# A change to a kernel

A Trainium2 kernel in raw Bass. Each change is traced through the code before it is run; then its result is given, and at the end why.

## The inputs

From the reference program:

~~~python
kernel_name = 'mk_decoder_postln_d1_seqx_r4_bf3e67'
~~~

The reference program's inputs, by name, type and shape:

~~~text
x: float32 [32, 256, 256]
fside_BxSxS_0: float32 [32, 256, 256]
ctx_1024: float32 [32, 77, 256]
mask_Bx16xSxS_bk1: bool [32, 16, 256, 256]
L0_attn_Wqkv: float32 [768, 256]
L0_attn_Wproj: float32 [256, 256]
L0_attn_bproj: float32 [256]
L0_xattn_Wq: float32 [1024, 256]
L0_xattn_bq: float32 [1024]
L0_xattn_Wk: float32 [1024, 256]
L0_xattn_bk: float32 [1024]
L0_xattn_Wgk: float32 [1024, 256]
L0_xattn_bgk: float32 [1024]
L0_xattn_Wv: float32 [1024, 256]
L0_xattn_bv: float32 [1024]
L0_xattn_Wgv: float32 [1024, 256]
L0_xattn_bgv: float32 [1024]
L0_xattn_Wo: float32 [256, 1024]
L0_xattn_bo: float32 [256]
L0_ffn_gate_weight: float32 [8, 256]
L0_ffn_ln_gamma: float32 [256]
L0_ffn_ln_beta: float32 [256]
L0_ffn_wi: float32 [8, 256, 1024]
L0_ffn_wo: float32 [8, 1024, 256]
L0_ffn_conf_w1: float32 [128, 256]
L0_ffn_conf_b1: float32 [128]
L0_ffn_conf_w2: float32 [1, 128]
L0_ffn_conf_b2: float32 [1]
L0_ffn_comp_w: float32 [1, 256]
L0_ffn_comp_b: float32 [1]
~~~

## The kernel

This version passes the check below. Parts that the changes do not touch are left out, as marked.

~~~python
from contextlib import ExitStack
from dataclasses import dataclass
import concourse.bass as bass
from concourse import mybir
ALU = mybir.AluOpType
ACT = mybir.ActivationFunctionType
AX = mybir.AxisListType
F32 = mybir.dt.float32
BF16 = mybir.dt.bfloat16
U8 = mybir.dt.uint8
F32R = mybir.dt.float32r
I32 = mybir.dt.int32
U32 = mybir.dt.uint32
P = 128
B, S, C = 32, 256, 256
TT = S // P
KC = C // P
LD = 16
HP = P // LD
# ... lines 20 to 24 left out
KT_TILES = (P, P, G)
PW = 3 * P
STEPS = XH * TT
E, I = 8, 1024
# ... lines 29 to 35 stand in the diff
SCALE = DK ** -0.5
NL = LD * HP + HP
RING = 2
OUTS = 4
VOUTS = 2
# ... lines 41 to 47 stand in the diff
    wproj: object
    wq: object
# ... lines 50 to 64 left out
def wait(eng, sem, value):
    if not isinstance(value, int) or value > 0:
        eng.wait_ge(sem, value)
def stand(eng, sem):
    eng.sem_inc(sem, 1)
def chain(eng, sem, b, per_batch):
    done = [0]
    def link(ins):
        done[0] += 1
        assert done[0] <= per_batch
        ins.then_inc(sem, 1)
        eng.wait_ge(sem, b * per_batch + done[0])
    return link, done
def decoder_kernel(nc, io):
# ... lines 79 to 93 stand in the diff
            def split(name, shape):
                return sb(name + "_hi", shape, F32R), sb(name + "_lo", shape, F32R)
            def sems(name, n):
                return [w.enter_context(nc.semaphore(f"{name}{i}")) for i in range(n)]
            weights = Weights(
                wqkv=split("wqkv", [P, KC, 3 * C]), wproj=sb("wproj", [P, KC, C]), wq=split("wq", [P, KC, XF]),
                wk=split("wk", [P, KC, XF]), wv=split("wv", [P, KC, XF]), wo=split("wo", [P, PAIRS, C]),
                wgate=sb("wgate", [P, KC, E]), col_bias=sb("col_bias", [P, 3, PAIRS]),
# ... lines 102 to 111 stand in the diff
            return ctx.enter_context(nc.sbuf_tensor(name, shape, dt))
        def split(name, shape):
            return sb(name + "_hi", shape, F32R), sb(name + "_lo", shape, F32R)
        def sem(name):
            return ctx.enter_context(nc.semaphore(name))
# ... lines 117 to 136 left out
        block = ctx.enter_context(nc.Block())
# ... lines 138 to 246 left out
            def store(n):
                g, j = divmod(n, PAIRS)
                c0, size = GROUPS[g]
                act.wait_ge(gk_ready, n + 1)
                act.dma_start(gk_dram[j][:, c0:c0 + size], weights.gk_out[:, n % OUTS, 0:size]
                              ).then_inc(weights.gk_stored[n % OUTS], 16)
# ... lines 253 to 300 left out
        def _(pool):
            for g, (c0, size) in enumerate(GROUPS):
                pool.wait_ge(ctx_loaded[g % 2], 16 * KC * (g // 2 + 1))
                if g >= 2:
                    pool.wait_ge(gk_full, PAIRS * (g - 1))
                    pool.wait_ge(gv_full, PAIRS // 2 * (g - 1))
                stand(pool, p_stood)
                src = ctx_in[:, g % 2, :, 0:size]
                hi, lo = (h[:, :, 0:size] for h in ctx_t[g % 2])
# ... lines 310 to 316 stand in the diff
        def split(name, shape):
            return sb(name + "_hi", shape, F32R), sb(name + "_lo", shape, F32R)
        def sem(name):
            return ctx.enter_context(nc.semaphore(name))
        def bank(name):
            return ctx.enter_context(nc.psum_tensor(name, [P, 512], F32))
        ident = consts[:, 0:P]
        before = consts[:, P:2 * P]
# ... lines 325 to 328 left out
        wgate, col_bias, row_bias = weights.wgate, weights.col_bias, weights.row_bias
# ... lines 330 to 360 left out
        prob_t = sb("prob_t", [P, 2, 3, S])
        o_t = split("o_t", [P, S])
        z2 = z
        stats = sb("stats", [P, TT, 6])
# ... lines 365 to 377 stand in the diff
        top_f = sb("top_f", [P, TT])
        rel = sb("rel", [P, TT, E])
        e_rel = sb("e_rel", [P, TT, E])
        e_sum = sb("e_sum", [P, TT])
        p_top = sb("p_top", [P, TT])
        onehot = sb("onehot", [P, TT, E])
# ... lines 384 to 390 stand in the diff
        score = [bank(f"score{i}") for i in range(4)]
# ... lines 392 to 397 left out
        mask_loaded = [sem(f"mask_loaded{i}") for i in range(2)]
# ... lines 399 to 405 stand in the diff
        exp_ready, feature_ready, lin_kv_ready = sem("exp_ready"), sem("feature_ready"), sem("lin_kv_ready")
# ... lines 407 to 417 left out
        out_full, o_rounded, o_ready = sem("out_full"), sem("o_rounded"), sem("o_ready")
        o_proj_full, o_proj_free = sem("o_proj_full"), sem("o_proj_free")
        var_ready, rstd_ready, x2_ready = sem("var_ready"), sem("rstd_ready"), sem("x2_ready")
        r_var_ready, r_rstd_ready = sem("r_var_ready"), sem("r_rstd_ready")
        normed_ready, affine_half, tok_ready = sem("normed_ready"), sem("affine_half"), sem("tok_ready")
        tok_t_full, tok_t_ready = sem("tok_t_full"), sem("tok_t_ready")
# ... lines 424 to 430 stand in the diff
        ZEROED = E * CAP // (P * TT)
        def flat(t):
            return t[:, :, :].rearrange("p a b -> p (a b)")
        def plain(t):
            return t.bitcast(F32)
        def periods(eng, period, first=1):
# ... lines 437 to 443 left out
        def _(sp):
# ... lines 445 to 448 left out
            def load_x(b):
                wait(sp, z_ready, b)
                stand(sp, sp_stood)
                sp.dma_start(x_in[:, :, :], batch_of(io["x"], b)).then_inc(x_loaded, 16)
            def load_f_t(b):
                wait(sp, f_split, b)
                stand(sp, sp_stood)
                sp.dma_start(f_t_in[:, :, :], batch_of(io["f_t"], b)[:, :, 0:S]).then_inc(f_t_loaded, 16)
            def load_mask(b, u):
                wait(sp, mask_ready, PAIRS * b + 2 * u - 2)
                stand(sp, sp_stood)
                n = STEPS // 4
# ... lines 461 to 469 stand in the diff
                sp.dma_start(k_s[:, j % RING, S:NK], gk_dram[j][:, bass.ds(b * G, G)]).then_inc(gk_loaded[j % RING], 16)
            def load_grid_values(b, i):
                wait(sp, out_full, PAIRS * b - (0 if i else PAIRS // 2))
                stand(sp, sp_stood)
                cols = slice(i * 512, i * 512 + 512)
                sp.dma_start(v_s[0:G, 2, cols], gv_dram[bass.ds(b * G, G), cols]).then_inc(gv_loaded[i], 16)
            def period(p):
                attend, front, route = parts(p)
# ... lines 478 to 482 left out
                if attend:
                    load_mask(p, 2)
                    load_grid_keys(p, 2)
                    load_grid_values(p, 1)
# ... lines 487 to 495 stand in the diff
                if attend:
# ... lines 497 to 502 stand in the diff
                    load_mask(p + 1, 1)
# ... lines 504 to 512 stand in the diff
            for i in range(OUTS):
                sp.wait_ge(weights.gk_stored[i], 16 * len(range(i, n_gk, OUTS)))
            for i in range(VOUTS):
                sp.wait_ge(weights.gv_stored[i], 16 * len(range(i, n_gv, VOUTS)))
            load_x(0)
# ... lines 518 to 524 stand in the diff
            def multiply(out, lhs, rhs, tiles, first=True, last=True, **how):
# ... lines 526 to 530 left out
                for k in range(tiles):
                    for i, (x, y) in enumerate(terms):
                        at = k * len(terms) + i
# ... lines 534 to 539 left out
            def transposed(ps, src):
                blocks = [(k, t) for k in range(KC) for t in range(TT)]
                for n, (k, t) in enumerate(blocks):
                    mm = pe.transpose(ps[:, n * P:n * P + P], src[:, t, k * P:k * P + P], ident)
                return mm
            def clear(p, j, k):
                attend, front, route = parts(p)
# ... lines 547 to 635 left out
            def others(p, j):
# ... lines 637 to 645 left out
                if j == 2 and front:
# ... lines 647 to 649 left out
                    ps = fill(p, j, 3)
# ... lines 651 to 656 left out
                if j == 3:
                    if front:
                        pe.wait_ge(feature_ready, 4 * n + 4)
                        pe.wait_ge(lin_kv_ready, n + 1)
                        for t in range(TT):
                            ps = fill(p, j, 1 + t)
# ... lines 663 to 666 left out
                if j == 4:
                    if attend:
                        values(p, 3, fill(p, j, 2))
                    if front:
                        ps = fill(p, j, 1)
                        pe.wait_ge(lin_a_ready, TT * n + TT)
                        transposed(ps, lin_a).then_inc(lin_t_full, 1)
# ... lines 674 to 680 stand in the diff
                        pe.wait_ge(lin_at_ready, n + 1)
                        for t in range(TT):
                            mm = multiply(ps[:, t * C:t * C + C], lin_at[:, :, t * P:t * P + P], wproj, KC)
                        mm.then_inc(lin_proj_full, 1)
                    if route:
                        ps = fill(p, j, 2)
# ... lines 687 to 690 left out
                if j == 6 and front:
                    pe.wait_ge(f_split, n + 1)
                    values(n, 0, fill(p, j, 2))
                    ps = fill(p, j, 1)
                    pe.wait_ge(x1_ready, n + 1)
                    transposed(ps, x1).then_inc(x1_t_full, 1)
                if j == 7:
                    if route:
                        ps = fill(p, j, 3)
# ... lines 700 to 704 left out
            def period(p):
                attend, front, route = parts(p)
# ... lines 707 to 742 left out
        def _(act):
# ... lines 744 to 836 left out
            act.wait_ge(pool_zeros, 2)
# ... lines 838 to 840 left out
        def _(dve):
            def moments(src, st, m, var, link, ready):
                for t in range(TT):
                    last = dve.bn_stats(st[:, t, :], src[:, t, :])
                link(last)
                stand(dve, dve_stood)
# ... lines 847 to 853 stand in the diff
                                             ALU.subtract, ALU.mult)
                last.then_inc(ready, 1)
            def mask_scores(p, j, m):
                s = STEPS * p + 4 * j + m
                c = column(4 * j + m)
                wait(dve, prob_ready, s - 3)
# ... lines 860 to 886 left out
            def query_features(n, link):
# ... lines 888 to 890 left out
                for k in range(KC):
                    last = dve.tensor_tensor(lin_kv[:, k, :], score[3][:, k * NL:k * NL + NL], own_head, ALU.mult)
                last.then_inc(lin_kv_ready, 1)
            def linear_out(n, link):
                for t in range(TT):
                    ps = score[1 + t]
# ... lines 897 to 900 left out
                    for k in range(KC):
                        last = dve.tensor_tensor(
# ... lines 903 to 913 left out
            def linear_norm(n):
                dve.wait_ge(l_rstd_ready, n + 1)
                wait(dve, x1_bias_ready, n)
# ... lines 917 to 921 left out
            def residual(r, link):
                dve.wait_ge(x1_bias_ready, r + 1)
                dve.wait_ge(o_proj_full, r + 1)
                dve.tensor_tensor(z2[:, :, :], o_proj[:, :].rearrange("p (t c) -> p t c", t=TT), x1_bias[:, :, :],
                                  ALU.add).then_inc(o_proj_free, 1)
# ... lines 927 to 942 stand in the diff
                                ).then_inc(logit_ready, 1)
                dve.wait_ge(logit_ready, r + 1)
                stand(dve, dve_stood)
# ... lines 946 to 948 left out
                dve.tensor_tensor(rel[:, :, :], logit[:, :, :], top[:, :, 0:1].to_broadcast([P, TT, E]),
                                  ALU.subtract).then_inc(rel_ready, 1)
            def choice(r, link):
# ... lines 952 to 955 left out
                link(dve.tensor_tensor(onehot[:, :, :], expert_no.unsqueeze(1).to_broadcast([P, TT, E]),
                                       top_f[:, :].unsqueeze(2).to_broadcast([P, TT, E]), ALU.is_equal))
                dve.tensor_tensor(seen[:, 1, :], seen[:, 0, :], onehot[:, 0, :], ALU.add).then_inc(seen_ready, 1)
            def top_weight(r, link):
# ... lines 960 to 965 stand in the diff
                                  onehot[:, :, :], ALU.mult).then_inc(own_rank_ready, 1)
# ... lines 967 to 981 stand in the diff
                    link, done = chain(dve, dve_chain, p + 1, CHAIN)
                if route:
                    rlink, rdone = chain(dve, dve_router_chain, p - 1, ROUTER_CHAIN)
                for j in range(PAIRS):
# ... lines 986 to 1030 left out
                    if j == 7 and attend and not route:
                        dve.sem_inc(own_rank_ready, 1)
# ... lines 1033 to 1044 stand in the diff
                    pool.wait_ge(mask_loaded[u % 2], 16 * (2 * b + u // 2 + 1))
                wait(pool, masked_ready, STEPS * b + 4 * (j - RING) + 4)
                stand(pool, pool_stood)
                slot, half_at = j % RING * 4, j % 2 * 4
                pool.tensor_scalar(mask_add[:, slot:slot + 4, 0:S], mask_in[:, u % 2, half_at:half_at + 4, :], MASKED,
                                   1.0, ALU.mult, ALU.mult).then_inc(mask_ready, 1)
            def split_in(b, src, halves, half_done, ready):
                pool.tensor_copy(halves[0][:, :, :], src).then_inc(half_done, 1)
# ... lines 1053 to 1065 left out
            def weigh(p, j, m):
# ... lines 1067 to 1069 left out
                pool.tensor_scalar(prob[:, m, 0:NK], prob[:, m, 0:NK], inv_total[:, c:c + 1], None,
                                   ALU.mult).then_inc(pool_weighted, 1)
            def add_rows(dst, src, n, ready):
                for t in range(TT):
                    last = pool.tensor_tensor(dst[:, t, :], src[:, t, :], row_bias[:, n, :], ALU.add)
                last.then_inc(ready, 1)
            def affine(r):
# ... lines 1077 to 1083 stand in the diff
                last.then_inc(tok_ready, 1)
            def scatter(r):
                pool.wait_ge(scatter_ready, r + 1)
                pool.wait_ge(tok_ready, r + 1)
                stand(pool, pool_stood)
# ... lines 1089 to 1095 stand in the diff
                n = p + 1
                for j in range(PAIRS):
# ... lines 1098 to 1114 left out
                    if j == 2:
                        if attend:
                            pool.wait_ge(x1_ready, p + 1)
                            wait(pool, o_proj_free, p)
# ... lines 1119 to 1127 stand in the diff
                        split_f(n)
# ... lines 1129 to 1135 stand in the diff
            pool.memset(lin_v[:, :, :, P:NL], 1.0).then_inc(pool_zeros, 1)
            pool.wait_ge(pool_zeros, 2)
            periods(pool, period)
            pool.wait_ge(scattered, 32 * B)
# ... lines 1140 to 1150 left out
    return slice(i * DK, i * DK + DK)
def is_zero(b):
# ... lines 1153 to 1159 stand in the diff
        def split(name, shape):
            return sb(name + "_hi", shape, F32R), sb(name + "_lo", shape, F32R)
        def sem(name):
            return ctx.enter_context(nc.semaphore(name))
        def flat(t):
            return t[:, :, :].rearrange("p a b -> p (a b)")
# ... lines 1166 to 1178 stand in the diff
        slots_loaded = [sem("slots_loaded0"), sem("slots_loaded1")]
        wi_loaded = [sem("wi_loaded0"), sem("wi_loaded1")]
        wo_loaded = [sem("wo_loaded0"), sem("wo_loaded1")]
        weight_rounded, weight_split = sem("weight_rounded"), sem("weight_split")
        t_full, slots_rounded, slots_split = sem("t_full"), sem("slots_rounded"), sem("slots_split")
# ... lines 1184 to 1192 stand in the diff
            src, halves = (wi_in[i], wi[i]) if n < PIECES // 2 else (wo_in[i], wo[i])
            cols = slice(n % (PIECES // 2) * PIECE, (n % (PIECES // 2) + 1) * PIECE)
            return [flat(t)[:, cols] for t in (src,) + halves]
        block = ctx.enter_context(nc.Block())
        def all_experts(eng, expert):
            for i in range(2):
                expert(0, i, False)
            with eng.Fori(1, E // 2 - 1) as g:
                for i in range(2):
                    expert(g, i, False)
            for i in range(2):
                expert(E // 2 - 1, i, i == 1)
        def following(g, i):
            return (g, 1) if i == 0 else (g + 1, 0)
        @block.sync
# ... lines 1208 to 1236 stand in the diff
                terms = [(lhs[0], rhs[0]), (lhs[0], rhs[1]), (lhs[1], rhs[0])]
# ... lines 1238 to 1240 left out
            def transposes(g, i):
                pe.wait_ge(slots_loaded[i], 16 * g + 16)
                for k in range(KC):
                    for t in range(ST):
                        mm = pe.transpose(ps_t[k][:, t * P:t * P + P], slots_in[i][:, t, k * P:k * P + P], ident)
                    mm.then_inc(t_full, 1)
            def expert(g, i, last):
                e = 2 * g + i
                pe.wait_ge(slots_split, KC * e + KC)
                pe.wait_ge(weight_split, PIECES * e + PIECES // 2)
                for f in range(IT):
                    wait(pe, gelu_ready, IT * e + f - 1)
                    for k in range(KC):
                        mm = products(ps_h[f % 2][:, :], [w[:, k, f * P:f * P + P] for w in wi[i]],
                                      [x[:, k, :] for x in slots_t], k == 0, k == KC - 1)
                    mm.then_inc(h_full, 1)
                if not last:
                    transposes(*following(g, i))
                pe.wait_ge(weight_split, PIECES * e + PIECES)
                for v in range(ST // 2):
                    wait(pe, o_ready, 2 * e + v - 1)
                    for u in (2 * v, 2 * v + 1):
                        for f in range(IT):
                            if u == 0:
                                pe.wait_ge(hidden_split, IT * e + f + 1)
                            mm = products(ps_o[v][:, (u % 2) * C:(u % 2) * C + C],
                                          [h[:, f, u * P:u * P + P] for h in hidden],
                                          [w[:, f, :] for w in wo[i]], f == 0, f == IT - 1)
                    mm.then_inc(o_full, 1)
# ... lines 1270 to 1272 left out
        def _(act):
            def weight(g, i, n):
                if n % (PIECES // 2) == 0:
                    act.wait_ge(wo_loaded[i] if n else wi_loaded[i], 16 * g + 16)
                src, hi, lo = piece(i, n)
                act.activation(hi, src, ACT.Copy).then_inc(weight_rounded, 1)
            def slots(g, i):
                for k in range(KC):
                    act.wait_ge(t_full, KC * (2 * g + i) + k + 1)
                    act.activation(slots_t[0][:, k, :], ps_t[k][:, :], ACT.Copy).then_inc(slots_rounded, 1)
            def expert(g, i, last):
                e = 2 * g + i
                for f in range(IT):
                    wait(act, hidden_split, IT * e + f - 1)
                    act.wait_ge(h_full, IT * e + f + 1)
                    act.activation(gelu[:, f % 2, :], ps_h[f % 2][:, :], ACT.Gelu).then_inc(gelu_ready, 1)
                    act.wait_ge(gelu_ready, IT * e + f + 1)
                    act.activation(hidden[0][:, f, :], gelu[:, f % 2, :], ACT.Copy).then_inc(hidden_rounded, 1)
                if not last:
                    slots(*following(g, i))
                    for n in range(PIECES):
                        weight(*following(g, i), n)
            slots(0, 0)
            for n in range(PIECES):
                weight(0, 0, n)
            all_experts(act, expert)
        @block.vector
        def _(dve):
            def plain(t):
                return t.bitcast(F32)
            def weight(g, i, n):
                dve.wait_ge(weight_rounded, PIECES * (2 * g + i) + n + 1)
                src, hi, lo = piece(i, n)
                dve.tensor_tensor(lo, src, plain(hi), ALU.subtract).then_inc(weight_split, 1)
            def slots(g, i):
                for k in range(KC):
# ... lines 1309 to 1468 stand in the diff
    def channels_first(w):
        return w.T.reshape(-1, P, w.shape[0]).transpose(1, 0, 2)
# ... lines 1471 to 1475 left out
    consts = np.concatenate([
        np.eye(P), np.triu(np.ones((P, P)), 1), np.ones((P, P)),
        head[:, None] == head[None], head[:, None] == np.arange(HP)[None],
        np.broadcast_to(np.arange(E)[None], (P, E))], axis=1).astype(np.float32)
# ... lines 1480 to 1509 left out
    io = {name: nc.dram_tensor("in_" + name, a.shape, mybir.dt.from_np(a.dtype), kind="ExternalInput").ap()
          for name, a in arrays.items()}
# ... lines 1512 to 1516 left out
~~~

## The check

Each version is built for the chip and then run in the instruction-level simulator with its race detector on. The run must end, and the outputs must be finite and agree with the reference within bounds. A version can fail by a data race, a semaphore race, a deadlock, NaN or inf, wrong values, a read of memory that it has not written, or a refusal by the build. The simulator fills memory that was never written with NaN and refuses most reads of bytes that still belong to an earlier tile.

## Change 1, to the kernel above

~~~diff
--- before.py
+++ after.py
@@ -29,7 +29,8 @@
 CAP = 512
 ST = CAP // P
 IT = I // P
-TILES = B * TT
+ROW = 2 * C + 2
+BEYOND = 1e5
 EPS_LIN = 1e-6
 EPS_LN = 1e-5
 MASKED = -1e30
@@ -41,7 +42,7 @@
 GROUP = 6 * G
 GROUPS = [(c, min(GROUP, B * G - c)) for c in range(0, B * G, GROUP)]
 CHAIN = 10
-ROUTER_CHAIN = 17
+ROUTER_CHAIN = 16
 @dataclass
 class Weights:
     wqkv: object
@@ -79,15 +80,11 @@
     with ExitStack() as keep:
         def dram(name, shape):
             return nc.dram_tensor(name, shape, F32, kind="Internal").ap()
-        x2_dram = dram("x2_dram", [B, P, TT, C])
-        slots_dram = dram("slots_dram", [E * CAP, C])
-        rows_dram = dram("rows_dram", [E * CAP, C])
-        consts = keep.enter_context(nc.sbuf_tensor("consts", [P, 3 * P + NL + E], F32))
-        weight = keep.enter_context(nc.sbuf_tensor("weight", [P, TILES], F32))
-        gather_at = keep.enter_context(nc.sbuf_tensor("gather_at", [P, TILES], I32))
-        half_pow = keep.enter_context(nc.sbuf_tensor("half_pow", [P, TT], F32))
+        slots_dram = dram("slots_dram", [E * CAP, ROW])
         gk_dram = dram("gk_dram", [PAIRS, P, B * G])
         gv_dram = dram("gv_dram", [B * G, XF])
+        consts = keep.enter_context(nc.sbuf_tensor("consts", [P, 3 * P + NL + E], F32))
+        half_pow = keep.enter_context(nc.sbuf_tensor("half_pow", [P, 2 * TT], F32))
         with ExitStack() as w:
             def sb(name, shape, dt=F32):
                 return w.enter_context(nc.sbuf_tensor(name, shape, dt))
@@ -102,10 +99,8 @@
                 row_bias=sb("row_bias", [P, 4, C]), gk_out=sb("gk_out", [P, OUTS, GROUP]),
                 gv_out=sb("gv_out", [P, VOUTS, XF]), gk_stored=sems("gk_stored", OUTS), gv_stored=sems("gv_stored", VOUTS))
             prepare(nc, io, consts, weights, gk_dram, gv_dram)
-            attention_and_router(nc, io, consts, weights, weight, gather_at, half_pow, x2_dram, slots_dram, gk_dram,
-                                 gv_dram)
-        experts(nc, io, consts, slots_dram, rows_dram)
-        combine(nc, io, weight, gather_at, half_pow, x2_dram, rows_dram)
+            attention_and_router(nc, io, consts, weights, half_pow, slots_dram, gk_dram, gv_dram)
+        experts(nc, io, consts, half_pow, slots_dram)
 def prepare(nc, io, consts, weights, gk_dram, gv_dram):
     with ExitStack() as ctx:
         def sb(name, shape, dt=F32):
@@ -310,7 +305,7 @@
                 pool.tensor_copy(hi, src).then_inc(ctx_rounded, 1)
                 pool.wait_ge(ctx_rounded, g + 1)
                 pool.tensor_tensor(lo, src, hi.bitcast(F32), ALU.subtract).then_inc(ctx_split, 1)
-def attention_and_router(nc, io, consts, weights, weight, gather_at, half_pow, x2_dram, slots_dram, gk_dram, gv_dram):
+def attention_and_router(nc, io, consts, weights, half_pow, slots_dram, gk_dram, gv_dram):
     with ExitStack() as ctx:
         def sb(name, shape, dt=F32):
             return ctx.enter_context(nc.sbuf_tensor(name, shape, dt))
@@ -365,13 +360,16 @@
         mv = sb("mv", [P, TT, 2])
         var_eps = sb("var_eps", [P, TT])
         rstd = sb("rstd", [P, TT])
-        x2 = sb("x2", [P, TT, C])
-        tok = sb("tok", [P, TT, C])
+        row = sb("row", [P, TT, ROW])
+        tok, x2, row_weight, row_token = row[:, :, 0:C], row[:, :, C:2 * C], row[:, :, 2 * C], row[:, :, 2 * C + 1]
+        base = sb("base", [P, TT, C])
+        token = sb("token", [P, TT])
+        above = sb("above", [P, 1])
         tok_t = sb("tok_t", [P, KC, S])
         r_stats = sb("r_stats", [P, TT, 6])
         r_mv = sb("r_mv", [P, TT, 2])
-        r_var = sb("r_var", [P, TT])
-        r_rstd = sb("r_rstd", [P, TT])
+        r_var = sb("r_var", [P, 2, TT])
+        r_rstd = sb("r_rstd", [P, 2, TT])
         logit = sb("logit", [P, TT, E])
         top = sb("top", [P, TT, 8])
         top_at = sb("top_at", [P, TT, 8], U32)
@@ -384,7 +382,6 @@
         seen = sb("seen", [P, TT, E])
         own_rank = sb("own_rank", [P, TT, E])
         rank = sb("rank", [P, TT])
-        kept_rank = sb("kept_rank", [P, TT])
         beyond = sb("beyond", [P, TT])
         slot_f = sb("slot_f", [P, TT])
         scatter_at = sb("scatter_at", [P, TT], I32)
@@ -399,7 +396,7 @@
         x_split, f_split, f_rounded = sem("x_split"), sem("f_split"), sem("f_rounded")
         x_rounded = sem("x_rounded")
         slots_zeroed, scattered = sem("slots_zeroed"), sem("scattered")
-        x2_stored, x2_free = sem("x2_stored"), sem("x2_free")
+        base_ready, base_stored, rows_free = sem("base_ready"), sem("base_stored"), sem("rows_free")
         pool_zeros, dve_zeros = sem("pool_zeros"), sem("dve_zeros")
         lin_kv_full, lin_q_full, lin_sum_full = sem("lin_kv_full"), sem("lin_q_full"), sem("lin_sum_full")
         lin_out_full, lin_t_full, lin_proj_full = sem("lin_out_full"), sem("lin_t_full"), sem("lin_proj_full")
@@ -424,7 +421,7 @@
         logits_full, logit_ready = sem("logits_full"), sem("logit_ready")
         rel_ready, e_rel_ready = sem("rel_ready"), sem("e_rel_ready")
         seen_ready, rank_full, own_rank_ready = sem("seen_ready"), sem("rank_full"), sem("own_rank_ready")
-        scatter_ready = sem("scatter_ready")
+        scatter_ready, token_ready = sem("scatter_ready"), sem("token_ready")
         dve_chain, dve_router_chain = sem("dve_chain"), sem("dve_router_chain")
         dve_stood, pool_stood, sp_stood = sem("dve_stood"), sem("pool_stood"), sem("sp_stood")
         block = ctx.enter_context(nc.Block())
@@ -461,9 +458,9 @@
                 sp.dma_start(mask_in[:, u % 2, :, :], batch_of(io["mask"], b, slice(u * n, u * n + n))
                              ).then_inc(mask_loaded[u % 2], 16)
             def store(b):
-                sp.wait_ge(x2_ready, b + 1)
+                sp.wait_ge(base_ready, b + 1)
                 stand(sp, sp_stood)
-                sp.dma_start(batch_of(x2_dram, b), x2[:, :, :]).then_inc(x2_stored, 16)
+                sp.dma_start(batch_of(io["out"], b), base[:, :, :]).then_inc(base_stored, 16)
             def load_grid_keys(b, j):
                 wait(sp, score_full, STEPS * b + 4 * (j - RING) + 4)
                 stand(sp, sp_stood)
@@ -487,9 +484,6 @@
                     load_grid_keys(p, 3)
                     load_mask(p, 3)
                     load_grid_keys(p, 4)
-                if route:
-                    store(p - 1)
-                if attend:
                     load_grid_keys(p, 5)
                 if front:
                     load_mask(p + 1, 0)
@@ -497,6 +491,8 @@
                     load_grid_keys(p, 6)
                 if front:
                     load_grid_values(p + 1, 0)
+                if route:
+                    store(p - 1)
                 if attend:
                     load_grid_keys(p, 7)
                 if front:
@@ -504,9 +500,9 @@
                     load_grid_keys(p + 1, 0)
                     load_grid_keys(p + 1, 1)
                 if route:
-                    sp.wait_ge(x2_stored, 16 * p)
+                    sp.wait_ge(base_stored, 16 * p)
                 if attend:
-                    sp.sem_inc(x2_free, 1)
+                    sp.sem_inc(rows_free, 1)
             load_x_t(0)
             load_f_t(0)
             n_gk, n_gv = grid_tiles()
@@ -518,7 +514,7 @@
             sp.wait_ge(pool_zeros, 1)
             slot_rows = slots_dram.rearrange("(n p t) c -> n p (t c)", p=P, t=TT)
             for n in range(ZEROED):
-                sp.dma_start(slot_rows[n], tok[:, :, :].rearrange("p t c -> p (t c)")).then_inc(slots_zeroed, 16)
+                sp.dma_start(slot_rows[n], flat(row)).then_inc(slots_zeroed, 16)
             periods(sp, period)
         @block.tensor
         def _(pe):
@@ -674,7 +670,7 @@
                     if route:
                         ps = fill(p, j, 3)
                         pe.wait_ge(tok_ready, p)
-                        transposed(ps, tok).then_inc(tok_t_full, 1)
+                        transposed(ps, row).then_inc(tok_t_full, 1)
                 if j == 5:
                     if front:
                         ps = fill(p, j, 1)
@@ -847,7 +843,8 @@
                 for t in range(TT):
                     last = dve.bn_aggr(m[:, t, :], st[:, t, :])
                 link(last)
-                dve.tensor_scalar(var[:, :], m[:, :, 1], EPS_LN, None, ALU.add).then_inc(ready, 1)
+                if ready is not None:
+                    dve.tensor_scalar(var[:, :], m[:, :, 1], EPS_LN, None, ALU.add).then_inc(ready, 1)
             def normalise(dst, src, m, rs, ready):
                 for t in range(TT):
                     last = dve.tensor_scalar(dst[:, t, :], src[:, t, :], m[:, t, 0:1], rs[:, t:t + 1],
@@ -927,16 +924,18 @@
                 dve.wait_ge(o_proj_free, r + 1)
                 moments(z2, stats, mv, var_eps, link, var_ready)
             def attended(r, link):
-                dve.wait_ge(x2_free, r + 1)
+                dve.wait_ge(rows_free, r + 1)
+                dve.wait_ge(slots_zeroed, 16 * ZEROED)
+                wait(dve, scattered, 32 * r)
                 dve.wait_ge(rstd_ready, r + 1)
                 normalise(x2, z2, mv, rstd, x2_ready)
                 dve.wait_ge(x2_ready, r + 1)
-                moments(x2, r_stats, r_mv, r_var, link, r_var_ready)
+                moments(x2, r_stats, r_mv, None, link, None)
+                dve.tensor_scalar(r_var[:, 0, :], r_mv[:, :, 1], EPS_LN, None, ALU.add)
+                dve.tensor_scalar(r_var[:, 1, :], r_mv[:, :, 1], EPS_LN / 4, None, ALU.add).then_inc(r_var_ready, 1)
             def tokens(r):
-                dve.wait_ge(slots_zeroed, 16 * ZEROED)
-                wait(dve, scattered, 32 * r)
                 dve.wait_ge(r_rstd_ready, r + 1)
-                normalise(tok, x2, r_mv, r_rstd, normed_ready)
+                normalise(tok, x2, r_mv, r_rstd[:, 0, :], normed_ready)
             def logits(r, link):
                 dve.wait_ge(logits_full, r + 1)
                 dve.tensor_copy(logit[:, :, :], score[2][:, 0:TT * E].rearrange("p (t e) -> p t e", e=E)
@@ -960,6 +959,9 @@
                 dve.wait_ge(e_rel_ready, r + 1)
                 link(dve.tensor_reduce(e_sum[:, :], e_rel[:, :, :], AX.X, ALU.add))
                 link(dve.reciprocal(p_top[:, :], e_sum[:, :]))
+                dve.tensor_scalar(row_weight, p_top[:, :], 0.5, None, ALU.mult)
+                link(dve.tensor_copy(row_token, token[:, :]))
+                link(dve.tensor_scalar(token[:, :], token[:, :], float(S), None, ALU.add))
             def slots(r, link):
                 dve.wait_ge(rank_full, r + 1)
                 dve.tensor_tensor(own_rank[:, :, :], score[3][:, 0:TT * E].rearrange("p (t e) -> p t e", e=E),
@@ -967,15 +969,10 @@
                 dve.wait_ge(own_rank_ready, r + 2)
                 link(dve.tensor_reduce(rank[:, :], own_rank[:, :, :], AX.X, ALU.add))
                 link(dve.tensor_tensor(seen[:, 0, :], seen[:, 1, :], onehot[:, 1, :], ALU.add))
-                link(dve.scalar_tensor_tensor(out=kept_rank[:, :], in0=rank[:, :], scalar=float(CAP), in1=rank[:, :],
-                                              op0=ALU.is_lt, op1=ALU.mult))
                 link(dve.tensor_scalar(beyond[:, :], rank[:, :], float(CAP), float(2 * E * CAP), ALU.is_ge, ALU.mult))
-                link(dve.scalar_tensor_tensor(out=slot_f[:, :], in0=top_f[:, :], scalar=float(CAP), in1=kept_rank[:, :],
+                link(dve.scalar_tensor_tensor(out=slot_f[:, :], in0=top_f[:, :], scalar=float(CAP), in1=rank[:, :],
                                               op0=ALU.mult, op1=ALU.add))
                 dve.tensor_tensor(scatter_at[:, :], slot_f[:, :], beyond[:, :], ALU.add).then_inc(scatter_ready, 1)
-                link(dve.tensor_copy(gather_at[:, bass.ds(r * TT, TT)], slot_f[:, :]))
-                link(dve.scalar_tensor_tensor(out=weight[:, bass.ds(r * TT, TT)], in0=rank[:, :], scalar=float(CAP),
-                                              in1=p_top[:, :], op0=ALU.is_lt, op1=ALU.mult))
             def period(p):
                 attend, front, route = parts(p)
                 if front:
@@ -1033,12 +1030,32 @@
                 assert not front or done[0] == CHAIN, done
                 assert not route or rdone[0] == ROUTER_CHAIN, rdone
             dve.memset(seen[:, :, :], 0.0).then_inc(dve_zeros, 1)
+            dve.tensor_reduce(above[:, :], before.unsqueeze(1), AX.X, ALU.add).then_inc(token_ready, 1)
+            dve.wait_ge(token_ready, 1)
+            for t in range(TT):
+                last = dve.tensor_scalar(token[:, t:t + 1], above[:, :], float(-TT), float(TT * (P - 1) + t), ALU.mult,
+                                         ALU.add)
+            last.then_inc(token_ready, 1)
+            dve.wait_ge(token_ready, 2)
             dve.wait_ge(dve_zeros, 1)
             periods(dve, period, first=2)
         @block.gpsimd
         def _(pool):
             def power(dst, src, ready):
-                pool.tensor_tensor(dst[:, :], src[:, :], half_pow[:, :], ALU.pow).then_inc(ready, 1)
+                pool.tensor_tensor(dst[:, :], src[:, :], half_pow[:, 0:TT], ALU.pow).then_inc(ready, 1)
+            def router_power():
+                pool.tensor_tensor(r_rstd[:, :, :].rearrange("p k t -> p (k t)"),
+                                   r_var[:, :, :].rearrange("p k t -> p (k t)"), half_pow[:, :], ALU.pow
+                                   ).then_inc(r_rstd_ready, 1)
+            def bases(r):
+                pool.wait_ge(rows_free, r + 1)
+                pool.wait_ge(x2_ready, r + 1)
+                pool.wait_ge(r_rstd_ready, r + 1)
+                stand(pool, pool_stood)
+                for t in range(TT):
+                    last = pool.tensor_scalar(base[:, t, :], x2[:, t, :], r_mv[:, t, 0:1], r_rstd[:, 1, t:t + 1],
+                                              ALU.subtract, ALU.mult)
+                last.then_inc(base_ready, 1)
             def mask(b, j):
                 u = j // 2
                 if j % 2 == 0:
@@ -1077,7 +1094,7 @@
                 pool.wait_ge(normed_ready, r + 1)
                 for n, op in ((2, ALU.mult), (3, ALU.add)):
                     for t in range(TT):
-                        last = pool.tensor_tensor(tok[:, t, :], tok[:, t, :], row_bias[:, n, :], op)
+                        last = pool.tensor_tensor(row[:, t, 0:C], row[:, t, 0:C], row_bias[:, n, :], op)
                     if n == 2:
                         last.then_inc(affine_half, 1)
                         pool.wait_ge(affine_half, r + 1)
@@ -1089,7 +1106,7 @@
                 for t in range(TT):
                     pool.indirect_dma_start(
                         out=slots_dram, out_offset=bass.IndirectOffsetOnAxis(ap=scatter_at[:, t:t + 1], axis=0),
-                        in_=tok[:, t, :], in_offset=None, bounds_check=last_slot, oob_is_err=False
+                        in_=row[:, t, :], in_offset=None, bounds_check=last_slot, oob_is_err=False
                     ).then_inc(scattered, 16)
             def period(p):
                 attend, front, route = parts(p)
@@ -1119,9 +1136,11 @@
                             add_rows(x1_bias, x1, 1, x1_bias_ready)
                         if route:
                             pool.wait_ge(r_var_ready, p)
-                            power(r_rstd, r_var, r_rstd_ready)
+                            router_power()
                     if j == 3 and route:
                         affine(p - 1)
+                    if j == 4 and route:
+                        bases(p - 1)
                     if j == 5 and front:
                         pool.wait_ge(l_var_ready, n + 1)
                         power(l_rstd, l_var, l_rstd_ready)
@@ -1129,7 +1148,8 @@
                     if j == 7 and route:
                         scatter(p - 1)
             last_slot = pool.to_reg(E * CAP - 1)
-            pool.memset(tok[:, :, :], 0.0).then_inc(pool_zeros, 1)
+            pool.memset(row[:, :, 0:2 * C + 1], 0.0)
+            pool.memset(row[:, :, 2 * C + 1:ROW], BEYOND).then_inc(pool_zeros, 1)
             pool.memset(half_pow[:, :], -0.5)
             pool.memset(mask_add[:, :, S:NK], 0.0)
             pool.memset(prob[:, :, NK:PW], 0.0)
@@ -1153,7 +1173,7 @@
     return isinstance(b, int) and b == 0
 def batch_of(ap, b, rows=slice(None)):
     return ap[bass.ds(b, 1), :, rows, :].rearrange("b p r c -> p (b r) c")
-def experts(nc, io, consts, slots_dram, rows_dram):
+def experts(nc, io, consts, half_pow, slots_dram):
     with ExitStack() as ctx:
         def sb(name, shape, dt=F32):
             return ctx.enter_context(nc.sbuf_tensor(name, shape, dt))
@@ -1166,13 +1186,18 @@
         ident = consts[:, 0:P]
         wi_in = [sb(f"wi_in{i}", [P, KC, I]) for i in range(2)]
         wo_in = [sb(f"wo_in{i}", [P, IT, C]) for i in range(2)]
-        slots_in = [sb(f"slots_in{i}", [P, ST, C]) for i in range(2)]
+        slots_in = [sb(f"slots_in{i}", [P, ST, ROW]) for i in range(2)]
         wi = [split(f"wi{i}", [P, KC, I]) for i in range(2)]
         wo = [split(f"wo_e{i}", [P, IT, C]) for i in range(2)]
         slots_t = split("slots_t", [P, KC, CAP])
         gelu = sb("gelu", [P, 2, CAP])
         hidden = split("hidden", [P, IT, CAP])
-        rows = sb("rows", [P, ST, C])
+        y = [sb(f"y{i}", [P, ST, C]) for i in range(2)]
+        token = [sb(f"token_at{i}", [P, ST], I32) for i in range(2)]
+        st = sb("st", [P, 2, 6])
+        m = sb("m", [P, 2, 2, 2])
+        var = sb("var", [P, 2, 2])
+        root = sb("root", [P, 2, 2])
         ps_t = [ctx.enter_context(nc.psum_tensor(f"ps_t{i}", [P, 512], F32)) for i in range(2)]
         ps_h = [ctx.enter_context(nc.psum_tensor(f"ps_h{i}", [P, 512], F32)) for i in range(2)]
         ps_o = [ctx.enter_context(nc.psum_tensor(f"ps_o{i}", [P, 512], F32)) for i in range(2)]
@@ -1184,9 +1209,12 @@
         h_full, gelu_ready = sem("h_full"), sem("gelu_ready")
         hidden_rounded, hidden_split = sem("hidden_rounded"), sem("hidden_split")
         o_full, o_ready = sem("o_full_e"), sem("o_ready_e")
-        rows_stored, e_stood = sem("rows_stored"), sem("e_stood")
+        token_ready, y_chain = sem("token_ready_e"), sem("y_chain")
+        var_done, root_done, y_ready = sem("var_done"), sem("root_done"), sem("y_ready")
+        out_stored = [sem("out_stored0"), sem("out_stored1")]
+        e_stood, v_stood, g_stood = sem("e_stood"), sem("v_stood"), sem("g_stood")
         slot_tiles = slots_dram.rearrange("(e t p) c -> e p t c", t=ST, p=P)
-        row_tiles = rows_dram.rearrange("(e t p) c -> e p t c", t=ST, p=P)
+        out_rows = io["out"].rearrange("b p t c -> (b p t) c")
         PIECES = IT
         PIECE = 2 * KC * I // PIECES
         def piece(i, n):
@@ -1208,29 +1236,17 @@
         def _(sp):
             def load(g, i):
                 e = 2 * g + i
-                wait(sp, t_full, KC * (e - 2) + KC)
+                wait(sp, o_ready, 2 * (e - 1))
                 wait(sp, weight_split, PIECES * (e - 2) + PIECES)
                 stand(sp, e_stood)
                 sp.dma_start(slots_in[i][:, :, :], batch_of(slot_tiles, e)).then_inc(slots_loaded[i], 16)
                 sp.dma_start(wi_in[i][:, :, :], batch_of(io["wi"], e)).then_inc(wi_loaded[i], 16)
                 sp.dma_start(wo_in[i][:, :, :], batch_of(io["wo_e"], e)).then_inc(wo_loaded[i], 16)
-            def store(g, i):
-                e = 2 * g + i
-                sp.wait_ge(o_ready, 2 * e + 2)
-                stand(sp, e_stood)
-                sp.dma_start(batch_of(row_tiles, e), rows[:, :, :]).then_inc(rows_stored, 16)
             load(0, 0)
             load(0, 1)
-            load(1, 0)
-            load(1, 1)
-            with sp.Fori(2, E // 2) as g:
+            with sp.Fori(1, E // 2) as g:
                 for i in range(2):
-                    store(g - 2, i)
                     load(g, i)
-            for g in (E // 2 - 2, E // 2 - 1):
-                for i in range(2):
-                    store(g, i)
-            sp.wait_ge(rows_stored, 16 * E)
         @block.tensor
         def _(pe):
             def products(out, lhs, rhs, first, last):
@@ -1309,160 +1325,81 @@
                     dve.wait_ge(slots_rounded, KC * (2 * g + i) + k + 1)
                     dve.tensor_tensor(slots_t[1][:, k, :], ps_t[k][:, :], plain(slots_t[0][:, k, :]),
                                       ALU.subtract).then_inc(slots_split, 1)
+            def tokens(g, i):
+                dve.wait_ge(slots_loaded[i], 16 * g + 16)
+                dve.tensor_copy(token[i][:, :], slots_in[i][:, :, 2 * C + 1]).then_inc(token_ready, 1)
+            def outputs(g, i, v):
+                e = 2 * g + i
+                if v == 0:
+                    wait(dve, out_stored[i], 16 * ST * g)
+                dve.wait_ge(o_full, 2 * e + v + 1)
+                for u in range(2):
+                    t = 2 * v + u
+                    last = dve.scalar_tensor_tensor(out=y[i][:, t, :], in0=ps_o[v][:, u * C:u * C + C],
+                                                    scalar=slots_in[i][:, t, 2 * C:2 * C + 1],
+                                                    in1=slots_in[i][:, t, C:2 * C], op0=ALU.mult, op1=ALU.add)
+                last.then_inc(o_ready, 1)
+                dve.wait_ge(o_ready, 2 * e + v + 1)
+                for u in range(2):
+                    last = dve.bn_stats(st[:, u, :], y[i][:, 2 * v + u, :])
+                last.then_inc(y_chain, 1)
+                dve.wait_ge(y_chain, 2 * (2 * e + v) + 1)
+                stand(dve, v_stood)
+                for u in range(2):
+                    last = dve.bn_aggr(m[:, v, u, :], st[:, u, :])
+                last.then_inc(y_chain, 1)
+                dve.wait_ge(y_chain, 2 * (2 * e + v) + 2)
+                dve.tensor_scalar(var[:, v, :], m[:, v, :, 1], EPS_LN / 4, None, ALU.add).then_inc(var_done, 1)
+            def norm(g, i, v):
+                dve.wait_ge(root_done, 2 * (2 * g + i) + v + 1)
+                for u in range(2):
+                    t = 2 * v + u
+                    last = dve.tensor_scalar(y[i][:, t, :], y[i][:, t, :], m[:, v, u, 0:1], root[:, v, u:u + 1],
+                                             ALU.subtract, ALU.mult)
+                last.then_inc(y_ready, 1)
             def expert(g, i, last):
                 e = 2 * g + i
+                tokens(g, i)
                 for f in range(IT):
                     dve.wait_ge(hidden_rounded, IT * e + f + 1)
                     dve.tensor_tensor(hidden[1][:, f, :], gelu[:, f % 2, :], plain(hidden[0][:, f, :]),
                                       ALU.subtract).then_inc(hidden_split, 1)
+                    if f == 0 and not (is_zero(g) and i == 0):
+                        norm(g - 1 + i, 1 - i, 1)
                 if not last:
                     slots(*following(g, i))
                     for n in range(PIECES):
                         weight(*following(g, i), n)
-                for v in range(ST // 2):
-                    dve.wait_ge(o_full, 2 * e + v + 1)
-                    wait(dve, rows_stored, 16 * e)
-                    dve.tensor_copy(rows[:, 2 * v:2 * v + 2, :],
-                                    ps_o[v][:, :].rearrange("p (t c) -> p t c", t=2)).then_inc(o_ready, 1)
+                outputs(g, i, 0)
+                norm(g, i, 0)
+                outputs(g, i, 1)
+                if last:
+                    norm(g, i, 1)
             slots(0, 0)
             for n in range(PIECES):
                 weight(0, 0, n)
             all_experts(dve, expert)
-def combine(nc, io, weight, gather_at, half_pow, x2_dram, rows_dram):
-    R = 4
-    with ExitStack() as ctx:
-        def sb(name, shape, dt=F32):
-            return ctx.enter_context(nc.sbuf_tensor(name, shape, dt))
-        def sem(name):
-            return ctx.enter_context(nc.semaphore(name))
-        at = sb("at", [P, R, TT], I32)
-        w = sb("w", [P, R, TT])
-        got = sb("got", [P, R, TT, C])
-        base = sb("base", [P, R, TT, C])
-        y = sb("y", [P, R, TT, C])
-        res = sb("res", [P, R, TT, C])
-        st = sb("st", [P, R, TT, 6])
-        m = sb("m", [P, R, TT, 2])
-        var = sb("var", [P, R, TT])
-        root = sb("root", [P, R, TT])
-        offset = sb("offset", [P, R, TT])
-        at_ready, w_ready = sem("at_ready"), sem("w_ready")
-        gathered = [sem(f"gathered{i}") for i in range(R)]
-        base_in = [sem(f"base_in{i}") for i in range(R)]
-        stored = [sem(f"stored{i}") for i in range(R)]
-        y_ready, var_done, root_done = sem("y_ready"), sem("var_done"), sem("root_done")
-        offset_ready, res_ready = sem("offset_ready"), sem("res_ready")
-        steps, stood, c_sp_stood, c_pool_stood = (
-            sem("c_steps"), sem("c_stood"), sem("c_sp_stood"), sem("c_pool_stood"))
-        STEPS_C = 2
-        block = ctx.enter_context(nc.Block())
-        def rings(eng, batch):
-            for i in range(R):
-                batch(0, i, i)
-            with eng.Fori(1, B // R) as g:
-                for i in range(R):
-                    batch(g, i, g * R + i)
-        @block.sync
-        def _(sp):
-            def load(g, i, b):
-                wait(sp, y_ready, b - R + 1)
-                stand(sp, c_sp_stood)
-                sp.dma_start(base[:, i, :, :], batch_of(x2_dram, b)).then_inc(base_in[i], 16)
-            def store(g, i, b):
-                sp.wait_ge(res_ready, b + 1)
-                stand(sp, c_sp_stood)
-                sp.dma_start(batch_of(io["out"], b), res[:, i, :, :]).then_inc(stored[i], 16)
-            for i in range(R):
-                load(0, i, i)
-            with sp.Fori(1, B // R) as g:
-                for i in range(R):
-                    load(g, i, g * R + i)
-                    store(g - 1, i, g * R + i - R)
-            for i in range(R):
-                store(B // R - 1, i, B - R + i)
-            for i in range(R):
-                sp.wait_ge(stored[i], 16 * (B // R))
         @block.gpsimd
         def _(pool):
-            last_slot = pool.to_reg(E * CAP - 1)
-            def gather(g, i, b):
-                pool.wait_ge(at_ready, b + 1)
-                wait(pool, y_ready, b - R + 1)
-                stand(pool, c_pool_stood)
-                for t in range(TT):
+            last_token = pool.to_reg(B * S - 1)
+            def scatter(g, i, v):
+                pool.wait_ge(y_ready, 2 * (2 * g + i) + v + 1)
+                stand(pool, g_stood)
+                for t in (2 * v, 2 * v + 1):
                     pool.indirect_dma_start(
-                        out=got[:, i, t, :], out_offset=None, in_=rows_dram,
-                        in_offset=bass.IndirectOffsetOnAxis(ap=at[:, i, t:t + 1], axis=0),
-                        bounds_check=last_slot, oob_is_err=False).then_inc(gathered[i], 16)
-            def power(i, b):
-                pool.wait_ge(var_done, b + 1)
-                pool.tensor_tensor(root[:, i, :], var[:, i, :], half_pow[:, :], ALU.pow).then_inc(root_done, 1)
-            gather(0, 0, 0)
-            gather(0, 1, 1)
-            for i in range(2, R):
-                gather(0, i, i)
-                power(i - 2, i - 2)
-            with pool.Fori(1, B // R) as g:
-                for i in range(R):
-                    gather(g, i, g * R + i)
-                    power((i - 2) % R, g * R + i - 2)
-            for b in (B - 2, B - 1):
-                power(b % R, b)
-        @block.scalar
-        def _(act):
-            def batch(g, i, b):
-                act.wait_ge(offset_ready, b + 1)
-                wait(act, stored[i], 16 * g)
-                for t in range(TT):
-                    last = act.activation(res[:, i, t, :], y[:, i, t, :], ACT.Identity, bias=offset[:, i, t:t + 1],
-                                          scale=root[:, i, t:t + 1])
-                last.then_inc(res_ready, 1)
-            rings(act, batch)
-        @block.vector
-        def _(dve):
-            def pick(g, i, b):
-                dve.tensor_copy(at[:, i, :], gather_at[:, bass.ds(b * TT, TT)]).then_inc(at_ready, 1)
-                dve.tensor_scalar(w[:, i, :], weight[:, bass.ds(b * TT, TT)], 0.5, None, ALU.mult).then_inc(w_ready, 1)
-            def front(g, i, b):
-                dve.wait_ge(w_ready, b + 1)
-                dve.wait_ge(gathered[i], 32 * g + 32)
-                dve.wait_ge(base_in[i], 16 * g + 16)
-                wait(dve, res_ready, b - R + 1)
-                for t in range(TT):
-                    last = dve.scalar_tensor_tensor(out=y[:, i, t, :], in0=got[:, i, t, :], scalar=w[:, i, t:t + 1],
-                                                    in1=base[:, i, t, :], op0=ALU.mult, op1=ALU.add)
-                last.then_inc(y_ready, 1)
-                dve.wait_ge(y_ready, b + 1)
-                for t in range(TT):
-                    last = dve.bn_stats(st[:, i, t, :], y[:, i, t, :])
-                last.then_inc(steps, 1)
-                dve.wait_ge(steps, STEPS_C * b + 1)
-                stand(dve, stood)
-                for t in range(TT):
-                    last = dve.bn_aggr(m[:, i, t, :], st[:, i, t, :])
-                last.then_inc(steps, 1)
-                dve.wait_ge(steps, STEPS_C * b + 2)
-                dve.tensor_scalar(var[:, i, :], m[:, i, :, 1], EPS_LN / 4, None, ALU.add).then_inc(var_done, 1)
-            def back(i, b):
-                dve.wait_ge(root_done, b + 1)
-                dve.scalar_tensor_tensor(out=offset[:, i, :], in0=m[:, i, :, 0], scalar=-1.0, in1=root[:, i, :],
-                                         op0=ALU.mult, op1=ALU.mult).then_inc(offset_ready, 1)
-            def ring(g, last=False):
-                for i in range(R):
-                    b = g * R + i
-                    front(g, i, b)
-                    if not last:
-                        pick(g + 1, i, b + R)
-                    if i >= 2 or not is_zero(g):
-                        back((i - 2) % R, b - 2)
-            for i in range(R):
-                pick(0, i, i)
-            ring(0)
-            with dve.Fori(1, B // R - 1) as g:
-                ring(g)
-            ring(B // R - 1, last=True)
-            for b in (B - 2, B - 1):
-                back(b % R, b)
+                        out=out_rows, out_offset=bass.IndirectOffsetOnAxis(ap=token[i][:, t:t + 1], axis=0),
+                        in_=y[i][:, t, :], in_offset=None, bounds_check=last_token, oob_is_err=False
+                    ).then_inc(out_stored[i], 16)
+            def expert(g, i, last):
+                e = 2 * g + i
+                pool.wait_ge(token_ready, e + 1)
+                for v in range(2):
+                    pool.wait_ge(var_done, 2 * e + v + 1)
+                    pool.tensor_tensor(root[:, v, :], var[:, v, :], half_pow[:, 0:2], ALU.pow).then_inc(root_done, 1)
+                    scatter(g, i, v)
+            all_experts(pool, expert)
+            for i in range(2):
+                pool.wait_ge(out_stored[i], 16 * ST * (E // 2))
 def _layout(a):
     import numpy as np
     f = {k: np.asarray(v) for k, v in a.items()}
~~~

### Trace

1. The diff, hunk by hunk.
- Constants: `ROW` = 514, `BEYOND` = 1e5, `ROUTER_CHAIN` 17 to 16.
- Memory: `x2_dram`, `rows_dram`, `weight` and `gather_at` go; `slots_dram` becomes [4096, 514]; `half_pow` becomes [P, 4].
- Router buffers: `row` [P,2,514] holds token, x2, weight and token number; new `base`, `token`, `above`; `r_var` and `r_rstd` double.
- SP: stores `base` to `out`, later in the period; `x2_free` becomes `rows_free`; zeroing sends `row`.
- PE transposes `row`.
- DVE: `attended`, `tokens`, `top_weight`, `slots`, and a token-number prologue.
- Pool: `router_power`, `bases`, `affine`, `scatter`, two memsets.
- Experts: `slots_in` widens, `y` and `token` get two buffers each, load waits change, a final norm and an indirect scatter into `out` come in; `combine` goes.

2. Chain count. Three links leave `slots` (`kept_rank`, `gather_at`, `weight`). Two enter `top_weight` (`row_token`, `token`). 17 - 3 + 2 = 16, which matches. `moments` keeps two links with `ready` None.

3. Token numbers. `before` is `triu(ones, 1)`, so row p sums to 127 - p. `above * -2 + 254 + t` gives 2p + t, and `out_rows` is `(b p t)`, so the row is 256b + 2p + t. `token` grows by `float(S)` = 256 after each copy. Batch 0 gives 0..255; batch 31 ends at 8191, exact in fp32. The writes wait on `token_ready` 1 and 2. The copy into `row_token` is linked before `token` is overwritten.

4. Zeroing. The memsets cover columns 0..512 and 513, which is all 514. Only the second increments `pool_zeros`. Does SP's wait at 1 cover the first? The Trainium skill's GPSIMD page says each core takes instruction N+1 after finishing its own share of N, and an instruction completes only when all eight cores do; the first has therefore finished. ZEROED = 16 pieces of 256 rows give 4096, so every slot row is written. An empty slot has weight 0 and token 100000, above the bound 8191, and is skipped.

5. Reuse of `row`. `attended(r)` writes x2 after `rows_free` r+1, `slots_zeroed` 256 and `scattered` 32r. The last covers both scatters of r-1. SP increments `rows_free` at the end of period r, after `base_stored` 16r, which implies `bases(r-1)` has read x2, `r_mv` and `r_rstd`. For r = 0, period 0 has no route and simply increments. Tokens, weight and token number are written after `attended`, in the same DVE stream. `scatter` waits for `scatter_ready` and `tok_ready`; `slots` follows `top_weight`, since the old `slots` consumed `p_top`.

6. Router root. `r_var[:,0]` has no increment, but `r_var[:,1]` follows it on the strict FIFO and carries it. Pool rewrites `r_rstd` in the next period; `tokens(r-1)` finished reading before `attended(r)`'s `r_var_ready`. `bases` waits on `r_rstd_ready`. Both of its pointer scalars are fp32 in SBUF, and no PSUM is touched by Pool.

7. Does the moved `store(p-1)` deadlock? It waits on `base_ready` p, produced by Pool at j = 4 of period p. At that point SP has issued grid keys through 6, mask (p+1, 0) and values (p+1, 0). Keys 7 and later loads lie behind it, then the `base_stored` wait and the `rows_free` increment. `bases(p-1)` needs `rows_free` p, given at the end of period p-1. Period 32 has route only: `store(31)` waits on 32, then `base_stored` 512. No cycle appears in the printed lines; several pair bodies are left out.

8. Dropped tokens. Rank at or above 512 adds 8192 to the slot, above 4095, so the scatter skips them. Their `out` row stays the base, normalised x2 with EPS_LN/4, the value the old combine gives with weight 0. Kept rows are overwritten in the experts block, after SP's `base_stored` wait.

9. Experts, loads. `load` e waits on `o_ready` 2(e-1): e = 2 waits on 2, both outputs of expert 0. That implies PE's earlier transposes of the same slots and DVE's token copy, replacing the `t_full` wait. `weight_split` still guards the inputs. Expert 1's PE transposes expert 2 only after this, and nothing in expert 0 needs load 2.

10. Experts, output path. `y_chain` for (e, v) waits on 2(2e+v)+1 and +2. (0,0) gives 1, 2; (3,1) gives 15, 16; (7,1) gives 31, 32. `norm` of (e-1, 1) runs at f = 0 of e, and the last expert adds its own. Pool does root (e,v) after the scatter of the previous piece, so `root` is reused after `y_ready`. `var[:, v]` is rewritten after `root_done` was waited for in `norm`. PSUM: PE waits on `o_ready` 2e+v-1, now met by the reader of `ps_o[v]`. That reader has one PSUM tensor input, which is legal.

11. `y[i]` reuse: `outputs(g, i, 0)` waits on `out_stored[i]` 64g, four DMAs of 16 per expert. The final value 256 is waited for on both semaphores.

12. `token[i]` reuse: `tokens(g, i)` writes it at the top of expert e, before that `out_stored` wait. Can the scatters of e-2 still be reading it? For e = 2, DVE has passed `norm(0,1,0)`, which waits on `root_done` 3. Pool produced that after issuing both v = 1 scatters of expert 0. The offsets are consumed by the Q7 cores while generating descriptors, and the skill's DMA page places that generation on GPSIMD; the later root instruction completes after it on the cores that did it. The data move is asynchronous but touches `y`, not `token`. If offsets were charged to the DMA until completion, this would be unordered, so a residual doubt remains.

13. Space. Experts bytes per partition: 32768 for inputs, 16448 slots, 65536 weights, 8192 `slots_t`, 4096 gelu, 32768 hidden, 8192 `y`, about 150 small, 2128 kept; about 170 thousand, well under 208 KiB. The attention block grows by roughly 1.5 KiB; its total is left out.

14. Weighing. Counts, token numbers, bounds and buffer reuse agree. The riskiest new access is DVE's write of `token[i]`; the `root_done` wait inside `norm` of the preceding expert orders it after the offset reads. The forecast is a pass, with a data race as the main alternative.

Verdict before the run: it passes the check (chance of passing: 66 in 100).

### Result

The version failed with a data race.

~~~text
RaceCondition: Single-core race (core 0)
WRITE(token_at0) without proper synchronization with prior op READ(token_at0) that updates out_stored0 to 16, but this WRITE only waited on out_stored0 >= 0.
Prior Instruction I-8707 :  PL DMACopy out=[dt.float32@out_set:[[256, 8192], [1, 256]]] in=[dt.float32@y0_set:[[1024, 128], [1, 256]], dt.int32@token_at0_set:[[4, 128], [1, 1]], R[Pool_val_8191_8700]] queue=qPoolDynamic mode=Copy oob_is_err=False cce_op=AluOpType.bypass single_packet=False ant_dge_precooked=False  update:S[out_stored0]+=16
Current Instruction I-8322 : DVE TensorCopy wait:S[slots_loaded0]>=R[DVE_tmp_8319] out=[dt.int32@token_at0_set:[[4, 128], [1, 4]]] in=[dt.float32@slots_in0_set+513:[[2056, 128], [514, 4]]]  update:S[token_ready_e]++1
~~~

## Trying a fix

Step 12's residual doubt is the fault: expert 2's `TensorCopy` I-8322 writes `token_at0` while scatter I-8707, taking `out_stored0` to 16, still counts as its reader; nothing had been awaited there (>= 0). The write needs 64g, so the wait in `outputs` moves up into `tokens`, covering `y[i]` too.

~~~diff
--- before.py
+++ after.py
@@ -1327,10 +1327,9 @@
                                       ALU.subtract).then_inc(slots_split, 1)
             def tokens(g, i):
+                wait(dve, out_stored[i], 16 * ST * g)
                 dve.wait_ge(slots_loaded[i], 16 * g + 16)
                 dve.tensor_copy(token[i][:, :], slots_in[i][:, :, 2 * C + 1]).then_inc(token_ready, 1)
             def outputs(g, i, v):
                 e = 2 * g + i
-                if v == 0:
-                    wait(dve, out_stored[i], 16 * ST * g)
                 dve.wait_ge(o_full, 2 * e + v + 1)
                 for u in range(2):
~~~

Four scatters of 16 per expert make 64g the full count of every earlier reader of `token[i]` and `y[i]`. No cycle arises: the last `norm` of expert e-2 ran during expert e-1, so its scatters can issue, and the next increments follow DVE's wait. `scatter_at` already has its `scattered` wait. No space or count changes. The main risk is a second fault in the new output path that this race hid. Chance of passing: 85 in 100.

The patched version passed the check.

The pass confirms that the race on `token_at0` is gone and none showed behind it; the patched version was not run on a chip. It cures the fault. For `y[i]`, "every earlier reader" is false: `dve.bn_stats` reads it too, in DVE's own stream. Given up is overlap of old scatters with all that DVE does in `expert` between `tokens` and `outputs`: the `hidden[1]` subtractions, the `norm` of the preceding expert, and `slots` and `weight` of the following one. Calling `tokens` after the wait in `outputs` would keep it, untested.

## Why change 1 failed

The rule comes from the message: an indirect DMA's offset operand is a read of that DMA, released by the DMA's own semaphore. `root_done` is an increment of another Pool instruction and does not release it. Before the change, `pick` rewrote `at[:, i, :]` only after `front` had waited for `gathered[i]` at 32g + 32.

Harm on a chip is unclear and not run. The skill pages say that Q7 cores generate the descriptors, but the moment at which they read the offsets is not settled here. The `root_done` ordering may protect them.

The trace in hindsight. The forecast was wrong at step 12. It raised exactly this pair, then closed it with "The offsets are consumed by the Q7 cores while generating descriptors" and with `root_done`. The count was right: `norm(0, 1, 0)` waits on `root_done` 3, which Pool issues after expert 0's scatters. The assumption was that an increment of a later Pool instruction also releases the DMA's offset operand.

The Trainium skill's DMA page names the completion semaphore as the ordering a kernel author has. The printed code showed the gap: the scatter's only update is `.then_inc(out_stored[i], 16)`, and in `expert` the call `tokens(g, i)` comes before the `out_stored` wait in `outputs(g, i, 0)`. Step 11 checked that wait for `y[i]` alone.

Step 14 repeated the closure, although step 12 itself had recorded the doubt. The patched version moves that one wait and leaves every count as it was. The numbers in steps 2, 10, 11 and 13 hold.

To carry over. When an indirect DMA's offset tile is reused with no drain between, check that its overwrite, like that of the data tile, comes after a wait on that DMA's own completion semaphore, not only after a semaphore of a later compute instruction on the issuing engine.
